# A change to a kernel

A Trainium2 kernel in raw Bass. Each change is traced through the code before it is run; then its result is given, and at the end why.

## The inputs

The reference program's inputs, by name, type and shape:

~~~text
x: float32 [4, 256, 128]
ctx_1024: float32 [4, 512, 128]
L0_attn_Wq: float32 [128, 128]
L0_attn_bq: float32 [128]
L0_attn_Wk: float32 [128, 128]
L0_attn_bk: float32 [128]
L0_attn_Wv: float32 [128, 128]
L0_attn_bv: float32 [128]
L0_attn_Wo: float32 [128, 128]
L0_attn_bo: float32 [128]
L0_xattn_Wq: float32 [128, 128]
L0_xattn_bq: float32 [128]
L0_xattn_Wk: float32 [128, 128]
L0_xattn_bk: float32 [128]
L0_xattn_Wv: float32 [128, 128]
L0_xattn_bv: float32 [128]
L0_ffn_Wr: float32 [8, 128]
L0_ffn_br: float32 [8]
L0_ffn_W1: float32 [8, 512, 128]
L0_ffn_b1: float32 [8, 512]
L0_ffn_W2: float32 [8, 128, 512]
L0_ffn_b2: float32 [8, 128]
~~~

## The kernel

This version passes the check below. Parts that the changes do not touch are left out, as marked.

~~~python
from contextlib import ExitStack
import concourse.bass as bass
from concourse import mybir
F32 = mybir.dt.float32
BF16 = mybir.dt.bfloat16
I32 = mybir.dt.int32
U32 = mybir.dt.uint32
ALU = mybir.AluOpType
ACT = mybir.ActivationFunctionType
AX = mybir.AxisListType
P = 128
B, S, D = 4, 256, 128
NT = S // P
TILES = B * NT
H = 16
DK = D // H
SK = 512
KT = SK // P
E, FF = 8, 512
FC = FF // P
PARTS = 3
STEP = 4
SHIFT = STEP * PARTS * DK
HOMES = ([(0, 3), (1, 4), (2,)], [(0,), (1,), (2,)])
STORES = [sum(len(homes) for homes in side) for side in HOMES]
PICKS = H
GROUP = 4
assert PARTS < STEP and SHIFT + PICKS <= P
VW = 32
EPS = 1e-5
DECAY = 0.25
REGION = B * S + P
ROWS = E * REGION + P
XW = D + 4
NOBODY = 1 << 20
FT = (B * S - E) // P + E
FT_OFTEN = FT - 2
FX = FT - E
EBITS, EWORD = 3, 8
RBITS, RWORD = 7, 3
FTE = -(-FX // EWORD) * EWORD
FTR = -(-FX // RWORD) * RWORD
FTP = max(FTE, FTR)
assert E <= 1 << EBITS and ROWS // P <= 1 << RBITS
ZBUF = 4
ONE2 = 0x3F803F80
TCOLS = S + 2 * E
SHUT = -1e30
CEIL = 1e30
UNITS = [(0, 0, 4), (0, 4, 4), (1, 0, 8), (0, 8, 4), (0, 12, 4), (1, 8, 8)]
NU = len(UNITS)
KBUF = 3
EBUF = 7
EARLY = 3
RESIDUAL = ("max", 2, 0)
START = [("proj", 0, 0), ("proj", 1, 0), ("rouse", 0, 0), ("ctx", 0, 0), ("ctx", 1, 0), ("ctx", 2, 0)]
LATER = [("max", 0, 0), ("max", 0, 1), ("rouse", 1, 2), ("max", 0, 2), ("rouse", 1, 2), ("max", 0, 3), ("rouse", 1, 2), ("max", 0, 4), ("rouse", 1, 2), ("shift", 0, 0), ("max", 0, 5),
         ("proj", 2, 0), ("exp", 0, 0), ("exp", 0, 1), ("exp", 0, 2), ("max", 1, 0), ("max", 1, 1),
         ("shift", 0, 1), ("pv", 0, 0), ("max", 1, 2), ("exp", 0, 3), ("exp", 0, 4), ("exp", 0, 5),
         ("shift", 1, 0), ("pv", 0, 1), ("max", 1, 3), ("max", 1, 4), ("ctx", 3, 0), ("max", 1, 5), ("exp", 1, 0),
         ("pv", 0, 2), ("pv", 0, 3), ("proj", 3, 0), ("max", 2, 0), ("max", 2, 1), ("shift", 1, 1), ("max", 2, 2),
         ("max", 2, 3), ("evac", 0, 0), ("max", 2, 4), ("shift", 2, 0), ("max", 2, 5), ("turn", 0, 0),
         ("exp", 1, 1), ("exp", 1, 2), ("exp", 1, 3), ("back", 0, 0), ("exp", 1, 4), ("exp", 1, 5), ("pv", 1, 0),
         ("exp", 2, 0), ("pv", 1, 1), ("max", 3, 0), ("shift", 2, 1), ("pv", 1, 2), ("out", 0, 0), ("pv", 1, 3),
         ("max", 3, 1), ("norm1", 0, 0), ("evac", 1, 0), ("exp", 2, 1), ("turn", 1, 0), ("exp", 2, 2),
         ("x1t", 0, 0), ("exp", 2, 3), ("exp", 2, 4), ("q2", 0, 0), ("exp", 2, 5), ("pv", 2, 0), ("relu", 0, 0),
         ("max", 3, 2), ("back", 1, 0), ("max", 3, 3), ("max", 3, 4), ("out", 1, 0), ("shift", 3, 0), ("pv", 2, 1),
         ("max", 3, 5), ("exp", 3, 0), ("pv", 2, 2), ("pv", 2, 3), ("norm1", 1, 0), ("evac", 2, 0), ("exp", 3, 1),
         ("shift", 3, 1), ("cross", 0, 0), ("turn", 2, 0), ("norm2", 0, 0), ("exp", 3, 2), ("x1t", 1, 0),
         ("exp", 3, 3), ("exp", 3, 4), ("q2", 1, 0), ("back", 2, 0), ("exp", 3, 5), ("pv", 3, 0), ("pv", 3, 1),
         ("relu", 1, 0), ("out", 2, 0), ("norm1", 2, 0), ("pv", 3, 2), ("x2t", 0, 0), ("pv", 3, 3), ("evac", 3, 0),
         ("cross", 1, 0), ("x1t", 2, 0), ("turn", 3, 0), ("q2", 2, 0), ("turn", 3, 1), ("route", 0, 0),
         ("back", 3, 0), ("back", 3, 1), ("out", 3, 0), ("norm2", 1, 0), ("norm1", 3, 0), ("relu", 2, 0),
         ("out", 3, 1), ("x1t", 3, 0), ("x2t", 1, 0), ("rank", 0, 0), ("norm1", 3, 1), ("cross", 2, 0),
         ("q2", 3, 0), ("x1t", 3, 1), ("route", 1, 0), ("norm2", 2, 0), ("q2", 3, 1), ("relu", 3, 0),
         ("rank", 1, 0), ("x2t", 2, 0), ("relu", 3, 1), ("route", 2, 0), ("cross", 3, 0), ("cross", 3, 1),
         ("norm2", 3, 0), ("rank", 2, 0), ("x2t", 3, 0), ("norm2", 3, 1), ("route", 3, 0), ("x2t", 3, 1),
         ("route", 3, 1), ("rank", 3, 0), ("rank", 3, 1), ("warm", 3, 18)]
def schedule():
    return START + LATER
def expert_schedule(first, past):
    out = [("gather", first, 0)]
    for i in range(first, past + 1):
        out += [("gather", i + 1, 0), ("up", i, 0), ("down", i - 1, 0)]
    return [p for p in out if first <= p[1] < past]
USES = {"proj": "mmm", "ctx": "mm", "max": "s", "shift": "m", "exp": "s", "back": "m", "out": "m",
        "x1t": "m", "q2": "m", "relu": "s", "cross": "m", "x2t": "m", "route": "m", "rank": "m",
        "gather": "m", "up": "s", "down": "m"}
def slots(order):
    at = {"s": 0, "m": 0}
    out = {}
    for piece in order:
        for j, ring in enumerate(USES.get(piece[0], "")):
            out[(*piece, j)] = (at[ring] % 2, at[ring] // 2)
            at[ring] += 1
    return out
def decoder_kernel(nc, xtok, xT, ctxT, wts, cols, rows, w1T, w2T, b1c, b2r, tables, out):
# ... lines 98 to 101 left out
    WQ, WK, WV, WO, XQ, XK, XV, WR = range(8)
    BQ, BK, XBQ, XBK, BV = range(5)
    BO, XBV, BR = range(3)
    q_dram = nc.dram_tensor("q_dram", [B, STORES[0], DK, H, S], BF16, kind="Internal").ap()
    k_dram = nc.dram_tensor("k_dram", [B, STORES[1], DK, H, S], BF16, kind="Internal").ap()
    sorted_dram = nc.dram_tensor("sorted_dram", [ROWS, XW], F32, kind="Internal").ap()
    with ExitStack() as ctx:
        def sb(name, shape, dt=F32):
            return ctx.enter_context(nc.sbuf_tensor(name, shape, dt))
        def psum(name, cols_):
            return ctx.enter_context(nc.psum_tensor(name, [P, cols_], F32))
        def sem(name):
            return ctx.enter_context(nc.semaphore(name))
# ... lines 115 to 124 left out
        def W(i):
            return w_sb[:, i * D:(i + 1) * D] if i < WR else w_sb[:, WR * D:WR * D + E]
        def R(i):
            return rows_sb[:, i * D:(i + 1) * D] if i < BR else rows_sb[:, BR * D:BR * D + E]
# ... lines 129 to 131 left out
        before = sb("before", [P, P], BF16)
# ... lines 133 to 163 left out
        x1 = sb("x1", [P, TILES, D])
        x1T = sb("x1T", [P, S])
        q2T = sb("q2T", [P, S])
        k2T = sb("k2T", [P, B, SK])
        v2 = sb("v2", [P, B, KT, D])
        sc2 = sb("sc2", [P, KT, S])
        x2 = sb("x2", [P, TILES, XW])
        x2T = sb("x2T", [P, S])
        lg = sb("lg", [P, NT, E])
        lgmax = sb("lgmax", [P, NT])
        hot = sb("hot", [P, NT, E])
        hotb = sb("hotb", [P, TILES, E], BF16)
        slotf = sb("slotf", [P, NT])
        regionb = sb("regionb", [1, E], BF16)
        slot32 = sb("slot32", [P, TILES], I32)
        total = sb("total", [1, E])
        more = sb("more", [1, E, E])
        ntile = sb("ntile", [1, E])
        ends = sb("ends", [1, E])
        past = sb("past", [1, FTP, E])
        past2 = sb("past2", [1, FTP, E])
        texp = sb("texp", [1, FTP])
        tfirst = sb("tfirst", [1, FTP])
        ntiles32 = sb("ntiles32", [1, 1], I32)
        eword = sb("eword", [1, FTE // EWORD])
# ... lines 189 to 197 left out
        xsT = [room[:, at + k * P:at + (k + 1) * P] for k in range(2)]
# ... lines 199 to 212 left out
        ps_o = psum("ps_o", 1024)
# ... lines 214 to 243 left out
        parts_ready = sem("parts_ready")
        mparts_ready = sem("mparts_ready")
        p_ready = sem("p_ready")
        pv_done = sem("pv_done")
        osb_ready = sem("osb_ready")
        turned = sem("turned")
        attn_ready = sem("attn_ready")
        x1_ready = sem("x1_ready")
        x2_ready = sem("x2_ready")
        hot_ready = sem("hot_ready")
        ranked = sem("ranked")
        blanked = sem("blanked")
        blank_ready = sem("blank_ready")
        placed = sem("placed")
        table_ready = sem("table_ready")
        ld_b2 = sem("ld_b2")
        ld_tab = sem("ld_tab")
        xt_full = [sem(f"xt_full{i}") for i in range(FT)]
        w1_full = [sem(f"w1_full{i}") for i in range(FT)]
        yo_ready = sem("yo_ready")
        vart_ready = sem("vart_ready")
        devt_ready = sem("devt_ready")
        done = sem("done")
        block = ctx.enter_context(nc.Block())
        def filled(eng, name, piece, j=0):
            slot, n = place[(*piece, j)]
            eng.wait_ge(ring[name][1][slot], n + 1)
            return ring[name][0][slot], ring[name][2][slot]
        def taken(eng, name, piece, j=0):
            slot, n = place[(*piece, j)]
            eng.wait_ge(ring[name][2][slot], n + 1)
        def vacant(pe, name, piece, j=0):
            slot, n = place[(*piece, j)]
            if n:
                pe.wait_ge(ring[name][2][slot], n)
            return ring[name][0][slot], ring[name][1][slot]
        def word_values(eng, words, k, bits, per_word, top):
            word = eng.value_load(words[0:1, k:k + 1], min_val=0, max_val=(1 << bits * per_word) - 1)
            return [((word >> bits * i) & ((1 << bits) - 1)).with_bounds(min_val=0, max_val=top)
                    for i in range(per_word)]
        def tile_experts(eng):
            return list(range(E)) + [e for k in range(FTE // EWORD) for e in word_values(eng, eword32, k, EBITS, EWORD, E - 1)]
        def of_expert(i, expert, n):
            return slice(expert * n, (expert + 1) * n) if i < E else bass.ds(expert * n, n)
        def tile_count(eng):
            return eng.value_load(ntiles32[0:1, 0:1], min_val=0, max_val=FX)
        def load_w1(eng, i, expert):
            eng.dma_start(w1_t[i].rearrange("p (a f) -> p a f", a=1),
                          w1T.rearrange("p (e f) -> p e f", e=E)[:, of_expert(i, expert, 1), :]).then_inc(w1_full[i], 16)
        def store(eng, b, w, i):
            for home in HOMES[w][i]:
                eng.dma_start((q_dram, k_dram)[w][b, home].rearrange("d h t -> h d t"), parts[:, b % 2, w, i, :])\
                    .then_inc(stored[b][w], 16)
        def halves(b):
            return 2 if b == 0 else 1
        def spread_rows(eng, b, w, half):
            n = H // halves(b)
            heads = slice(half * n, (half + 1) * n)
            eng.wait_ge(stored[b][w], 16 * STORES[w])
            for c in range(PARTS):
                block = c if w == 0 else 0
                eng.dma_start((qx, kx)[w][c:SHIFT:STEP, b, heads, :],
                              (q_dram, k_dram)[w][b, block:block + PARTS, :, heads, :].rearrange("i d h t -> (i d) h t"))\
                    .then_inc(spread[b][half], 16)
        span = B * SK // 2
        @block.sync
        def _(sp):
# ... lines 311 to 315 left out
            def pick_one_head(b):
                sp.dma_start(kx[SHIFT:SHIFT + PICKS, b, :, :].rearrange("r (u h) t -> r u (h t)", u=2).bitcast(F32),
                             tables[0:PICKS, NTAB:NTAB + H * S // 4].unsqueeze(1).to_broadcast([PICKS, 2, H * S // 4]))\
                    .then_inc(pick_rows[b], 16)
            for piece in order:
                kind, b, u = piece
                if kind == "proj":
# ... lines 323 to 347 left out
                    if b == 2:
                        sp.dma_start(b1_sb[:, :], b1c).then_inc(ld_ffn, 16)
                        sp.wait_ge(blank_ready, 1)
                        sp.dma_start(sorted_dram[E * REGION:, :], blank[:, :]).then_inc(blanked, 16)
                if kind == "exp" and 0 <= NU * (b - 2) + u < E:
                    e = NU * (b - 2) + u
                    filled(sp, "s", piece)
                    sp.dma_start(sorted_dram[e * REGION:(e + 1) * REGION, :].rearrange("(p n) w -> p n w", p=P),
                                 blank[:, :].unsqueeze(1).to_broadcast([P, REGION // P, XW])).then_inc(blanked, 16)
                if kind == "pv" and b == B - 1:
                    sp.wait_ge(pv_done, 4 * b + u + 1)
# ... lines 359 to 366 left out
            def load_tokens(i, at):
                sp.dma_start(xt[i], at).then_inc(xt_full[i], 16)
            sp.wait_ge(placed, 16 * TILES)
            for e in range(E):
                load_tokens(e, sorted_dram[e * REGION:e * REGION + P, :])
            sp.wait_ge(table_ready, 1)
            experts = tile_experts(sp)
            filled(sp, "s", ("exp", B - 1, NU - 1))
            sp.wait_ge(table_ready, 2)
            blocks = [n for k in range(FTR // RWORD) for n in word_values(sp, rword32, k, RBITS, RWORD, E * REGION // P)]
            for i in range(E, FT_OFTEN):
# ... lines 378 to 384 left out
        def _(pool):
            pool.dma_start(cols_sb[:, :], cols).then_inc(ld_cols, 16)
            signals = {}
            def own(ins, signal=pool_done):
                signals[signal.name] = signals.get(signal.name, 0) + 1
                ins.then_inc(signal, 1)
                pool.wait_ge(signal, signals[signal.name])
            slots_ = vx[:, :, :, :, :].rearrange("p b t h w -> p (b t h) w")
# ... lines 393 to 397 left out
                                   pattern=[[-1, P]], channel_multiplier=1))
            own(pool.affine_select(out=maskb[:, :, :], in_=maskb[:, :, :], compare_op=ALU.is_ge, fill=SHUT, base=0,
                                   pattern=[[0, 4], [-1, P]], channel_multiplier=1))
            own(pool.tensor_copy(identb[:, :], ident[:, :]), consts)
            pool.dma_start(rows_sb[:, :], rows.partition_broadcast(P)).then_inc(ld_rows, 16)
            pool.wait_ge(parts_ready, 8)
            for b in range(1, B):
                for x in (kx, qx):
                    own(pool.memset(x[:, b, :, :].bitcast(U32), 0), cleared_rest)
            own(pool.memset(blank[:, :], 0.0))
            own(pool.memset(blank[:, D:D + 1].bitcast(I32), NOBODY), blank_ready)
            own(pool.memset(mhalf[:, :], -0.5))
            own(pool.memset(x2[:, :, D:XW], 0.0))
            own(pool.iota(x2[:, :, D].bitcast(I32), pattern=[[P, TILES]], base=0, channel_multiplier=1))
            own(pool.memset(onesb[:, :], 1.0))
            own(pool.affine_select(out=before[:, :], in_=onesb[:, :], compare_op=ALU.is_gt, fill=0.0, base=0,
                                   pattern=[[1, P]], channel_multiplier=-1))
            pool.wait_ge(ld_tab, 32)
            own(pool.tensor_copy(regionb[:, :], region[0:1, :]), consts)
            pool.wait_ge(ld_x, 16)
            pool.wait_ge(ld_rows, 16)
            filled(pool, "s", RESIDUAL)
            own(pool.tensor_tensor(x_sb[:, :, :], x_sb[:, :, :],
                                   R(BO).unsqueeze(1).to_broadcast([P, TILES, D]), ALU.add), residual_ready)
            for kind, b, u in order:
# ... lines 423 to 428 left out
                if kind == "rank":
                    if b == 0:
                        pool.wait_ge(blanked, 16 * (E + 1))
                    pool.wait_ge(ranked, b + u + 1)
                    for n in [b * NT + t for t in tiles_of(b, u)]:
                        pool.indirect_dma_start(out=sorted_dram, out_offset=bass.IndirectOffsetOnAxis(ap=slot32[:, n:n + 1], axis=0),
                                                in_=x2[:, n, :], in_offset=None).then_inc(placed, 16)
            def write_tile(i):
                pool.wait_ge(yo_ready, i + 1)
                pool.indirect_dma_start(out=out, out_offset=bass.IndirectOffsetOnAxis(
                    ap=xt[i][:, D:D + 1].bitcast(I32), axis=0), in_=yo[i], in_offset=None,
                    bounds_check=B * S - 1, oob_is_err=False).then_inc(done, 16)
            def write_tiles(first, past):
                for i in range(first, past):
                    write_tile(i)
                pool.wait_ge(done, 16 * past)
            pool.wait_ge(table_ready, 1)
            count = tile_count(pool)
            write_tiles(*spans[0])
# ... lines 448 to 450 left out
        def _(act):
# ... lines 452 to 455 left out
            for piece in order:
# ... lines 457 to 494 left out
                if kind == "shift":
                    mt, free = filled(act, "m", piece)
                    for g in range(H // 2 // GROUP):
                        heads = slice(u * H // 2 + g * GROUP, u * H // 2 + (g + 1) * GROUP)
                        act.activation(qx[SHIFT:SHIFT + PICKS, b, heads, :],
                                       mt[SHIFT:SHIFT + PICKS, 0:S].unsqueeze(1).to_broadcast([PICKS, GROUP, S]), ACT.Copy)\
                            .then_inc(free if g else shifted[b], 1)
                if kind == "exp":
                    sc, free = filled(act, "s", piece)
                    k = NU * b + u
                    if k >= EBUF:
                        ob, ou = divmod(k - EBUF, NU)
                        act.wait_ge(pv_done, 4 * ob + (2 if ou < 3 else 4))
                    act.activation(es[:, k % EBUF, :], sc[:, :], ACT.Exp, scale=float(DK) ** -0.5).then_inc(free, 1)
                if kind == "evac":
                    act.wait_ge(pv_done, 4 * b + 4)
# ... lines 511 to 513 left out
                    act.activation(osb[:, 2:4, :], ps_o[:, 512:1024].rearrange("p (g q) -> p g q", g=2),
                                   ACT.Copy).then_inc(osb_ready, 1)
                if kind == "back":
                    at, free = filled(act, "m", piece)
                    qs = slice(tiles_of(b, u)[0] * P, (tiles_of(b, u)[-1] + 1) * P)
                    act.activation(attnT[:, qs], at[:, qs], ACT.Identity, bias=cols_sb[:, BV:BV + 1]).then_inc(free, 1)
                if kind == "x1t":
                    at, free = filled(act, "m", piece)
                    qs = slice(tiles_of(b, u)[0] * P, (tiles_of(b, u)[-1] + 1) * P)
                    act.activation(x1T[:, qs], at[:, qs], ACT.Copy).then_inc(free, 1)
                if kind == "q2":
                    at, free = filled(act, "m", piece)
                    qs = slice(tiles_of(b, u)[0] * P, (tiles_of(b, u)[-1] + 1) * P)
                    act.activation(q2T[:, qs], at[:, qs], ACT.Identity, bias=cols_sb[:, XBQ:XBQ + 1]).then_inc(free, 1)
                if kind == "relu":
                    at, free = filled(act, "s", piece)
                    ts = tiles_of(b, u)
                    act.activation(sc2[:, :, ts[0] * P:(ts[-1] + 1) * P],
                                   at[:, 0:KT * len(ts) * P].rearrange("p (k q) -> p k q", k=KT), ACT.Relu).then_inc(free, 1)
                if kind == "x2t":
                    at, free = filled(act, "m", piece)
                    qs = slice(tiles_of(b, u)[0] * P, (tiles_of(b, u)[-1] + 1) * P)
                    act.activation(x2T[:, qs], at[:, qs], ACT.Copy).then_inc(free, 1)
            act.activation(first_root[:, :], zero[:, :], ACT.Sqrt)
            act.wait_ge(table_ready, 1)
            experts = tile_experts(act)
            act.wait_ge(ld_ffn, 16 * (4 + 1))
            count = tile_count(act)
            def deviation(i):
                act.wait_ge(vart_ready, i + 1)
                act.activation(devt[:, i % ZBUF:i % ZBUF + 1], vart[:, i % ZBUF:i % ZBUF + 1], ACT.Sqrt)\
                    .then_inc(devt_ready, 1)
            def tiles(first, past):
                for piece in expert_schedule(first, past):
                    kind, i, _u = piece
                    if kind == "gather":
                        at, free = filled(act, "m", piece)
                        if i >= 2:
                            filled(act, "s", ("up", i - 2, 0))
                        act.activation(xsT[i % 2], at[:, 0:P], ACT.Copy).then_inc(free, 1)
                    if kind == "up":
                        if i - 2 >= first:
                            deviation(i - 2)
                        at, free = filled(act, "s", piece)
                        if i >= 2:
                            filled(act, "m", ("down", i - 2, 0))
                        for c in range(FC):
                            ins = act.activation(hT[i % 2][:, c * P:(c + 1) * P], at[:, c * P:(c + 1) * P], ACT.Relu,
                                                 bias=b1_sb[:, bass.ds(experts[i] * FC + c, 1) if i >= E else slice(i * FC + c, i * FC + c + 1)])
                        ins.then_inc(free, 1)
                for i in range(past - 2, past):
                    deviation(i)
            tiles(*spans[0])
            with act.If(count > FT_OFTEN - E):
                tiles(*spans[1])
        @block.tensor
        def _(pe):
            pe.wait_ge(ld_x0, 16)
            pe.wait_ge(ld_qk, 16)
            def keep_warm(times):
                for _i in range(times):
                    pe.matmul(ps_o[:, 0:512], identb[:, :], maskb[:, :, :], start=True, stop=True)
            for piece in order:
                kind, b, u = piece
                if kind == "proj":
                    if b:
                        pe.wait_ge(ld_xT[b // 2], 16)
                    xTb = xT_sb[:, b * S:(b + 1) * S]
                    for w in (WQ, WK):
                        y, full = vacant(pe, "m", piece, w)
                        pe.matmul(y[:, 0:S], W(w), xTb, start=True, stop=True).then_inc(full, 1)
                    if b == 0:
                        pe.wait_ge(ld_wv, 16)
# ... lines 587 to 590 left out
                if kind == "ctx":
# ... lines 592 to 594 left out
                    k2, full = vacant(pe, "m", piece, 0)
                    pe.matmul(k2[:, :], W(XK), cT, start=True, stop=True).then_inc(full, 1)
                    v, full = vacant(pe, "m", piece, 1)
                    for t in range(KT):
# ... lines 599 to 604 left out
                if kind == "max":
                    if u == 0:
                        pe.wait_ge(pick_rows[b], 16)
                    if u == 0 or b == 0 and u == NU // 2:
                        pe.wait_ge(spread[b][u // (NU // 2) if b == 0 else 0], 32 * PARTS)
                    sc, full = vacant(pe, "s", piece)
                    t, h0, _n = max_unit(u)
# ... lines 612 to 622 left out
                if kind == "warm":
                    pe.wait_ge(attn_ready, B + 1)
                    keep_warm(u)
                if kind == "shift":
# ... lines 627 to 685 left out
                if kind == "q2":
                    taken(pe, "m", ("x1t", b, u))
                    at, full = vacant(pe, "m", piece)
                    qs = slice(tiles_of(b, u)[0] * P, (tiles_of(b, u)[-1] + 1) * P)
                    pe.matmul(at[:, qs], W(XQ), x1T[:, qs], start=True, stop=True).then_inc(full, 1)
                if kind == "relu":
                    taken(pe, "m", ("q2", b, u))
# ... lines 693 to 722 left out
                if kind == "rank":
# ... lines 724 to 729 left out
                    at, full = vacant(pe, "m", piece)
                    def add(t, lhsT, rhs, start=False, stop=False):
                        return pe.matmul(at[:, t * E:(t + 1) * E], lhsT, rhs, start=start, stop=stop, skip_group_check=True)
                    last = [NT] if b * NT + ts[-1] == TILES - 1 else []
                    for t in ts:
                        add(t, onesb[0:1, :], regionb[0:1, :], start=(t == ts[0]))
                    for m in range(first):
                        for t in ts + last:
                            add(t, onesb[:, :], hotb[:, m, :])
                    pe.wait_ge(hot_ready, b + u + 1)
                    for t in ts + last:
                        for m in range(first, min(b * NT + t, TILES - 1)):
                            add(t, onesb[:, :], hotb[:, m, :])
                        if t < NT:
                            mm = add(t, before[:, :], hotb[:, b * NT + t, :], stop=(t == (ts + last)[-1]))
                        else:
                            mm = add(t, onesb[:, :], hotb[:, TILES - 1, :], stop=True)
                    mm.then_inc(full, 1)
            pe.wait_ge(ld_ffn, 16 * (4 + 1))
            pe.wait_ge(table_ready, 1)
            experts = tile_experts(pe)
            count = tile_count(pe)
            keep_warm(4)
            def tiles(first, past):
                for piece in expert_schedule(first, past):
                    kind, i, _u = piece
                    if kind == "gather":
                        pe.wait_ge(xt_full[i], 16)
                        at, full = vacant(pe, "m", piece)
                        pe.transpose(at[:, 0:P], xt[i][:, 0:D], ident[:, :]).then_inc(full, 1)
                    if kind == "up":
                        pe.wait_ge(w1_full[i], 16)
                        taken(pe, "m", ("gather", i, 0))
                        at, full = vacant(pe, "s", piece)
                        for c in range(FC):
                            mm = pe.matmul(at[:, c * P:(c + 1) * P], w1_t[i][:, c * P:(c + 1) * P], xsT[i % 2],
                                           start=True, stop=True)
                        mm.then_inc(full, 1)
                    if kind == "down":
                        taken(pe, "s", ("up", i, 0))
                        at, full = vacant(pe, "m", piece)
                        w2 = w2_sb[:, of_expert(i, experts[i], 1), :, :].rearrange("p a c d -> p (a c) d")
                        for c in range(FC):
                            mm = pe.matmul(at[:, 0:D], hT[i % 2][:, c * P:(c + 1) * P], w2[:, c, :],
                                           start=(c == 0), stop=(c == FC - 1))
                        mm.then_inc(full, 1)
            tiles(*spans[0])
            with pe.If(count > FT_OFTEN - E):
                tiles(*spans[1])
        @block.vector
        def _(v):
            link = [0]
            def mark(ins):
                link[0] += 1
                ins.then_inc(dve, 1)
                return link[0]
            def own(ins):
                v.wait_ge(dve, mark(ins))
            def variance(k, ts):
                for t in ts:
                    ins = v.bn_stats(stats[:, t, :], z[k][:, t, :])
                own(ins)
                for t in ts:
                    ins = v.bn_aggr(mv[:, k, t, :], stats[:, t, :])
                own(ins)
                some = slice(ts[0], ts[-1] + 1)
                v.tensor_scalar(var[:, k, some], mv[:, k, some, 1], EPS, None, ALU.add).then_inc(var_ready, 1)
            def normalise(k, dst, ts, ready):
                for t in ts:
                    ins = v.tensor_scalar(dst[:, t, :], z[k][:, t, :], mv[:, k, t, 0:1], rstd[:, k, t:t + 1],
                                          ALU.subtract, ALU.mult)
                ins.then_inc(ready, 1)
            v.memset(zero[:, :], 0.0).then_inc(zero_ready, 1)
            for x in (kx, qx):
                v.memset(x[:, 0, :, :].bitcast(U32), 0).then_inc(cleared, 1)
            for piece in order:
                kind, b, u = piece
                if kind == "proj":
# ... lines 808 to 812 left out
                    for w in range(2):
# ... lines 814 to 816 left out
                        v.scalar_tensor_tensor(out=rest[:, w, :], in0=y[:, 0:S], scalar=cols_sb[:, BQ + w:BQ + w + 1],
                                               in1=p[0], op0=ALU.add, op1=ALU.subtract).then_inc(free, 1)
                        taken(v, "m", piece, w)
                        v.tensor_copy(p[1], rest[:, w, :]).then_inc(parts_ready, 1)
                        v.wait_ge(parts_ready, 4 * b + 2 * w + 1)
                        v.tensor_tensor(p[2], rest[:, w, :], p[1], ALU.subtract).then_inc(parts_ready, 1)
                if kind == "ctx":
                    if b < EARLY:
                        v.wait_ge(ld_cols, 16)
                        k2, free = filled(v, "m", piece, 0)
                        v.tensor_scalar(k2T[:, b, :], k2[:, :], cols_sb[:, XBK:XBK + 1], None, ALU.add).then_inc(free, 1)
                    vp, free = filled(v, "m", piece, 1)
                    v.wait_ge(ld_rows, 16)
                    v.tensor_tensor(v2[:, b, :, :], vp[:, :].rearrange("p (k d) -> p k d", k=KT),
                                    R(XBV).unsqueeze(1).to_broadcast([P, KT, D]), ALU.add).then_inc(free, 1)
                if kind == "max":
                    sc, free = filled(v, "s", piece)
                    t, h0, n = max_unit(u)
                    ins = v.tensor_reduce(mx[:, b % 2, h0:h0 + n, t], sc[:, :].rearrange("p (h k) -> p h k", h=n), AX.X, ALU.max)
                    ins.then_inc(free, 1)
                    if u % (NU // 2) == NU // 2 - 1:
                        for last in (u - 1, u):
# ... lines 839 to 844 left out
                        v.scalar_tensor_tensor(out=mparts[:, b % 2, half, :, 1, :], in0=m, scalar=-1.0, in1=mparts[:, b % 2, half, :, 0, :],
                                               op0=ALU.mult, op1=ALU.subtract).then_inc(mparts_ready, 1)
                if kind == "exp":
                    v.wait_ge(ld_tab, 32)
# ... lines 849 to 854 left out
                if kind == "turn":
# ... lines 856 to 863 left out
                    for t in ts:
                        ins = v.tensor_tensor(attn[:, t, :].rearrange("p (h d) -> p h d", h=H), o[:, t, :, 0:DK],
                                              rden[:, t, :].unsqueeze(2).to_broadcast([P, H, DK]), ALU.mult)
                        if t != ts[-1]:
                            own(ins)
                    ins.then_inc(attn_ready, 1)
                if kind == "out":
                    y, free = filled(v, "m", piece)
# ... lines 872 to 876 left out
                    ins = v.tensor_tensor(z[0][:, some, :], y[:, 0:NT * D].rearrange("p (t d) -> p t d", t=NT)[:, some, :],
                                          x_sb[:, b * NT + ts[0]:b * NT + ts[-1] + 1, :], ALU.add)
                    ins.then_inc(free, 1)
                    taken(v, "m", piece)
                    variance(0, ts)
# ... lines 882 to 884 left out
                if kind == "cross":
# ... lines 886 to 891 left out
                    ins = v.tensor_tensor(z[1][:, some, :], y[:, 0:NT * D].rearrange("p (t d) -> p t d", t=NT)[:, some, :],
                                          x1[:, b * NT + ts[0]:b * NT + ts[-1] + 1, :], ALU.add)
                    ins.then_inc(free, 1)
                    taken(v, "m", piece)
                    variance(1, ts)
                if kind == "norm2":
                    v.wait_ge(rstd_ready, norm_at[("cross", b, u)])
                    normalise(1, x2[:, b * NT:(b + 1) * NT, 0:D], tiles_of(b, u), x2_ready)
                if kind == "route":
# ... lines 901 to 905 left out
                    v.tensor_tensor(lg[:, some, :], at[:, 0:NT * E].rearrange("p (t e) -> p t e", t=NT)[:, some, :],
                                    R(BR).unsqueeze(1).to_broadcast([P, len(ts), E]), ALU.add).then_inc(free, 1)
                    taken(v, "m", piece)
                    own(v.tensor_reduce(lgmax[:, some], lg[:, some, :], AX.X, ALU.max))
# ... lines 910 to 917 left out
                if kind == "rank":
                    at, free = filled(v, "m", piece)
                    ts = tiles_of(b, u)
                    some = slice(ts[0], ts[-1] + 1)
                    numbers = slice(b * NT + ts[0], b * NT + ts[-1] + 1)
                    ins = v.tensor_tensor(lg[:, some, :], at[:, 0:NT * E].rearrange("p (t e) -> p t e", t=NT)[:, some, :],
                                          hotb[:, numbers, :], ALU.mult)
                    if numbers.stop < TILES:
                        ins.then_inc(free, 1)
                        taken(v, "m", piece)
                    else:
                        own(ins)
                    own(v.tensor_reduce(slotf[:, some], lg[:, some, :], AX.X, ALU.add))
                    v.tensor_copy(slot32[:, numbers], slotf[:, some]).then_inc(ranked, 1)
                    if numbers.stop == TILES:
                        v.tensor_copy(total[:, :], at[0:1, NT * E:(NT + 1) * E]).then_inc(free, 1)
            taken(v, "m", ("rank", B - 1, NT - 1))
            own(v.tensor_tensor(more[:, :, :], total[:, :].unsqueeze(2).to_broadcast([1, E, E]),
                                fills.unsqueeze(1).to_broadcast([1, E, E]), ALU.is_gt))
            own(v.tensor_reduce(ntile[:, :], more[:, :, :], AX.X, ALU.add))
            own(v.tensor_tensor(more[:, :, :], lower, ntile[:, :].unsqueeze(1).to_broadcast([1, E, E]), ALU.mult))
            own(v.tensor_reduce(ends[:, :], more[:, :, :], AX.X, ALU.add))
            own(v.tensor_tensor(past[:, :, :], ends[:, :].unsqueeze(1).to_broadcast([1, FTP, E]), number, ALU.is_lt))
            own(v.tensor_reduce(texp[:, :], past[:, :, :], AX.X, ALU.add))
            own(v.tensor_tensor(past2[:, :, :], past[:, :, :], ntile[:, :].unsqueeze(1).to_broadcast([1, FTP, E]), ALU.mult))
            own(v.tensor_reduce(tfirst[:, :], past2[:, :, :], AX.X, ALU.add))
            own(v.scalar_tensor_tensor(out=past[:, :, 0], in0=texp[:, :], scalar=E - 1.0, in1=eplace,
                                       op0=ALU.min, op1=ALU.mult))
            own(v.tensor_reduce(eword[:, :], past[:, 0:FTE, 0].rearrange("p (k i) -> p k i", i=EWORD), AX.X, ALU.add))
            v.tensor_copy(ntiles32[:, :], ends[:, E - 1:E])
            v.tensor_copy(eword32[:, :], eword[:, :]).then_inc(table_ready, 1)
            own(v.scalar_tensor_tensor(out=tfirst[:, :], in0=texp[:, :], scalar=float(REGION // P), in1=tfirst[:, :],
                                       op0=ALU.mult, op1=ALU.subtract))
# ... lines 951 to 953 left out
            own(v.tensor_reduce(rword[:, :], tfirst[:, 0:FTR].rearrange("p (k i) -> p k i", i=RWORD), AX.X, ALU.add))
            v.tensor_copy(rword32[:, :], rword[:, :]).then_inc(table_ready, 1)
            v.wait_ge(table_ready, 2)
            v.wait_ge(ld_b2, 16)
            experts = tile_experts(v)
            def residual(i):
                v.wait_ge(xt_full[i], 16)
                return v.tensor_tensor(xres[i % 2], xt[i][:, 0:D],
                                       b2_sb[:, of_expert(i, experts[i], 1), :].rearrange("p a d -> p (a d)"), ALU.add)
            def normalise_tile(i):
                k = i % ZBUF
                v.wait_ge(devt_ready, i + 1)
                own(v.reciprocal(rstdt[:, k:k + 1], devt[:, k:k + 1]))
                v.tensor_scalar(yo[i], zt[k], mvt[:, k, 0:1], rstdt[:, k:k + 1], ALU.subtract, ALU.mult)\
                    .then_inc(yo_ready, 1)
            def tiles(first, past):
                own(residual(first))
                for piece in expert_schedule(first, past):
                    kind, i, _u = piece
                    if kind == "down":
                        if i - 1 >= first:
                            normalise_tile(i - 1)
                        at, free = filled(v, "m", piece)
                        k = i % ZBUF
                        v.tensor_tensor(zt[k], at[:, 0:D], xres[i % 2], ALU.add).then_inc(free, 1)
                        taken(v, "m", piece)
                        own(v.bn_stats(st[i % 2], zt[k]))
                        own(v.bn_aggr(mvt[:, k, :], st[i % 2]))
                        v.tensor_scalar(vart[:, k:k + 1], mvt[:, k, 1:2], EPS, None, ALU.add).then_inc(vart_ready, 1)
                        if i + 1 < past:
                            own(residual(i + 1))
                normalise_tile(past - 1)
            count = tile_count(v)
            tiles(*spans[0])
            with v.If(count > FT_OFTEN - E):
                tiles(*spans[1])
NTAB = S + 3 * E + E * E + FTP * E + 2 * FTP
def shape_tables(np):
    late = np.arange(S)[None, :] - np.arange(P)[:, None]
    decay = np.where(late >= 0, np.maximum(late, 1).astype(np.float64) ** -DECAY, 0.0)
    e = np.arange(E)
    flat = [E - e, REGION * e, np.where(e > 0, P * e, NOBODY), (e[None, :] <= e[:, None]).ravel(),
            np.repeat(np.arange(FTP) + 1, E),
            1 << EBITS * (np.arange(FTP) % EWORD), 1 << RBITS * (np.arange(FTP) % RWORD)]
    flat = np.concatenate(flat)
    tables = np.concatenate([decay, np.broadcast_to(flat, (P, flat.size))], axis=1).astype(np.float32)
    pick = np.arange(P)[:, None] % (H // 2) == np.arange(H // 2)[None, :]
    pick = np.repeat(np.where(pick, ONE2, 0).astype(np.uint32), S // 2, axis=1).view(np.float32)
    return np.concatenate([tables, pick], axis=1)
def tiles_of(b, u):
    return [u] if b == B - 1 else list(range(NT))
def max_unit(u):
    half, k = divmod(u, NU // 2)
    return (0, 8 * half, 8) if k == 0 else (1, 8 * half + 4 * (k - 1), 4)
def where(kt, h):
    for k, (t, h0, n) in enumerate(UNITS):
        if t == kt and h0 <= h < h0 + n:
            return k, (h - h0) * (S - kt * P)
def kernel(**inputs):
# ... lines 1013 to 1032 left out
    for name, v in arrays.items():
        arrays[name] = np.ascontiguousarray(v)
        args.append(nc.dram_tensor(name, v.shape, mybir.dt.from_np(v.dtype), kind="ExternalInput").ap())
    args.append(nc.dram_tensor("out", (B * S, D), F32, kind="ExternalOutput").ap())
# ... lines 1037 to 1040 left out
~~~

## The check

Each version is built for the chip and then run in the instruction-level simulator with its race detector on. The run must end, and the outputs must be finite and agree with the reference within bounds. A version can fail by a data race, a semaphore race, a deadlock, NaN or inf, wrong values, a read of memory that it has not written, or a refusal by the build. The simulator fills memory that was never written with NaN and refuses most reads of bytes that still belong to an earlier tile.

## Change 1, to the kernel above

~~~diff
--- before.py
+++ after.py
@@ -52,6 +52,7 @@
 KBUF = 3
 EBUF = 7
 EARLY = 3
+SORTED = 2
 RESIDUAL = ("max", 2, 0)
 START = [("proj", 0, 0), ("proj", 1, 0), ("rouse", 0, 0), ("ctx", 0, 0), ("ctx", 1, 0), ("ctx", 2, 0)]
 LATER = [("max", 0, 0), ("max", 0, 1), ("rouse", 1, 2), ("max", 0, 2), ("rouse", 1, 2), ("max", 0, 3), ("rouse", 1, 2), ("max", 0, 4), ("rouse", 1, 2), ("shift", 0, 0), ("max", 0, 5),
@@ -71,18 +72,28 @@
          ("relu", 1, 0), ("out", 2, 0), ("norm1", 2, 0), ("pv", 3, 2), ("x2t", 0, 0), ("pv", 3, 3), ("evac", 3, 0),
          ("cross", 1, 0), ("x1t", 2, 0), ("turn", 3, 0), ("q2", 2, 0), ("turn", 3, 1), ("route", 0, 0),
          ("back", 3, 0), ("back", 3, 1), ("out", 3, 0), ("norm2", 1, 0), ("norm1", 3, 0), ("relu", 2, 0),
-         ("out", 3, 1), ("x1t", 3, 0), ("x2t", 1, 0), ("rank", 0, 0), ("norm1", 3, 1), ("cross", 2, 0),
-         ("q2", 3, 0), ("x1t", 3, 1), ("route", 1, 0), ("norm2", 2, 0), ("q2", 3, 1), ("relu", 3, 0),
-         ("rank", 1, 0), ("x2t", 2, 0), ("relu", 3, 1), ("route", 2, 0), ("cross", 3, 0), ("cross", 3, 1),
-         ("norm2", 3, 0), ("rank", 2, 0), ("x2t", 3, 0), ("norm2", 3, 1), ("route", 3, 0), ("x2t", 3, 1),
-         ("route", 3, 1), ("rank", 3, 0), ("rank", 3, 1), ("warm", 3, 18)]
+         ("out", 3, 1), ("x1t", 3, 0), ("x2t", 1, 0), ("rank", 0, 0), ("norm1", 3, 1), ("cross", 2, 0), ("mark", 0, 0),
+         ("q2", 3, 0), ("x1t", 3, 1), ("route", 1, 0), ("norm2", 2, 0), ("q2", 3, 1), ("perm", 0, 0), ("relu", 3, 0),
+         ("rank", 1, 0), ("x2t", 2, 0), ("relu", 3, 1), ("mark", 1, 0), ("route", 2, 0), ("cross", 3, 0), ("cross", 3, 1),
+         ("norm2", 3, 0), ("rank", 2, 0), ("perm", 1, 0), ("x2t", 3, 0), ("norm2", 3, 1), ("mark", 2, 0), ("route", 3, 0), ("x2t", 3, 1),
+         ("route", 3, 1), ("rank", 3, 0), ("rank", 3, 1), ("perm", 2, 0),
+         ("mark", 3, 0), ("mark", 3, 1), ("perm", 3, 0), ("perm", 3, 1), ("warm", 3, 2)]
 def schedule():
     return START + LATER
 def expert_schedule(first, past):
-    out = [("gather", first, 0)]
+    out = []
+    if first < SORTED:
+        out = [("sorted", i, 0) for i in range(SORTED)] + [("up", 0, 0)]
+        for i in range(1, SORTED):
+            out += [("up", i, 0), ("down", i - 1, 0)]
+        out.append(("down", SORTED - 1, 0))
+        first = SORTED
+    out.append(("gather", first, 0))
     for i in range(first, past + 1):
-        out += [("gather", i + 1, 0), ("up", i, 0), ("down", i - 1, 0)]
-    return [p for p in out if first <= p[1] < past]
+        out += [("gather", i + 1, 0), ("up", i, 0)]
+        if i > first:
+            out.append(("down", i - 1, 0))
+    return [p for p in out if p[1] < past]
 USES = {"proj": "mmm", "ctx": "mm", "max": "s", "shift": "m", "exp": "s", "back": "m", "out": "m",
         "x1t": "m", "q2": "m", "relu": "s", "cross": "m", "x2t": "m", "route": "m", "rank": "m",
         "gather": "m", "up": "s", "down": "m"}
@@ -173,7 +184,9 @@
         lgmax = sb("lgmax", [P, NT])
         hot = sb("hot", [P, NT, E])
         hotb = sb("hotb", [P, TILES, E], BF16)
-        slotf = sb("slotf", [P, NT])
+        slotf = sb("slotf", [P, TILES])
+        places = sb("places", [P, P])
+        onehot = sb("onehot", [P, TILES, SORTED, P])
         regionb = sb("regionb", [1, E], BF16)
         slot32 = sb("slot32", [P, TILES], I32)
         total = sb("total", [1, E])
@@ -253,6 +266,9 @@
         hot_ready = sem("hot_ready")
         ranked = sem("ranked")
         blanked = sem("blanked")
+        marked = sem("marked")
+        sorted_ready = sem("sorted_ready")
+        xs_ready = sem("xs_ready")
         blank_ready = sem("blank_ready")
         placed = sem("placed")
         table_ready = sem("table_ready")
@@ -407,6 +423,8 @@
             own(pool.memset(blank[:, :], 0.0))
             own(pool.memset(blank[:, D:D + 1].bitcast(I32), NOBODY), blank_ready)
             own(pool.memset(mhalf[:, :], -0.5))
+            own(pool.iota(places[:, :].bitcast(I32), pattern=[[1, P]], base=0, channel_multiplier=0))
+            own(pool.tensor_copy(places[:, :], places[:, :].bitcast(I32)))
             own(pool.memset(x2[:, :, D:XW], 0.0))
             own(pool.iota(x2[:, :, D].bitcast(I32), pattern=[[P, TILES]], base=0, channel_multiplier=1))
             own(pool.memset(onesb[:, :], 1.0))
@@ -535,10 +553,8 @@
                     qs = slice(tiles_of(b, u)[0] * P, (tiles_of(b, u)[-1] + 1) * P)
                     act.activation(x2T[:, qs], at[:, qs], ACT.Copy).then_inc(free, 1)
             act.activation(first_root[:, :], zero[:, :], ACT.Sqrt)
-            act.wait_ge(table_ready, 1)
-            experts = tile_experts(act)
             act.wait_ge(ld_ffn, 16 * (4 + 1))
-            count = tile_count(act)
+            experts = list(range(E))
             def deviation(i):
                 act.wait_ge(vart_ready, i + 1)
                 act.activation(devt[:, i % ZBUF:i % ZBUF + 1], vart[:, i % ZBUF:i % ZBUF + 1], ACT.Sqrt)\
@@ -546,7 +562,13 @@
             def tiles(first, past):
                 for piece in expert_schedule(first, past):
                     kind, i, _u = piece
+                    if kind == "sorted":
+                        act.wait_ge(sorted_ready, 1)
+                        act.activation(xsT[i % 2], ps_o[:, 512 + i * P:512 + (i + 1) * P], ACT.Copy).then_inc(xs_ready, 1)
                     if kind == "gather":
+                        if i == SORTED:
+                            act.wait_ge(table_ready, 1)
+                            experts.extend(tile_experts(act)[E:])
                         at, free = filled(act, "m", piece)
                         if i >= 2:
                             filled(act, "s", ("up", i - 2, 0))
@@ -564,7 +586,7 @@
                 for i in range(past - 2, past):
                     deviation(i)
             tiles(*spans[0])
-            with act.If(count > FT_OFTEN - E):
+            with act.If(tile_count(act) > FT_OFTEN - E):
                 tiles(*spans[1])
         @block.tensor
         def _(pe):
@@ -745,21 +767,34 @@
                         else:
                             mm = add(t, onesb[:, :], hotb[:, TILES - 1, :], stop=True)
                     mm.then_inc(full, 1)
+                if kind == "perm":
+                    pe.wait_ge(marked, b + u + 1)
+                    pe.wait_ge(attn_ready, B + 1)
+                    for n in [b * NT + t for t in tiles_of(b, u)]:
+                        for e in range(SORTED):
+                            mm = pe.matmul(ps_o[:, 512 + e * P:512 + (e + 1) * P], x2[:, n, 0:D], onehot[:, n, e, :],
+                                           start=(n == 0 and e == 0), stop=(n == TILES - 1), skip_group_check=True)
+                    if n == TILES - 1:
+                        mm.then_inc(sorted_ready, 1)
             pe.wait_ge(ld_ffn, 16 * (4 + 1))
-            pe.wait_ge(table_ready, 1)
-            experts = tile_experts(pe)
-            count = tile_count(pe)
-            keep_warm(4)
+            experts = list(range(E))
             def tiles(first, past):
                 for piece in expert_schedule(first, past):
                     kind, i, _u = piece
                     if kind == "gather":
+                        if i == SORTED:
+                            pe.wait_ge(table_ready, 1)
+                            experts.extend(tile_experts(pe)[E:])
+                            keep_warm(3)
                         pe.wait_ge(xt_full[i], 16)
                         at, full = vacant(pe, "m", piece)
                         pe.transpose(at[:, 0:P], xt[i][:, 0:D], ident[:, :]).then_inc(full, 1)
                     if kind == "up":
                         pe.wait_ge(w1_full[i], 16)
-                        taken(pe, "m", ("gather", i, 0))
+                        if i < SORTED:
+                            pe.wait_ge(xs_ready, i + 1)
+                        else:
+                            taken(pe, "m", ("gather", i, 0))
                         at, full = vacant(pe, "s", piece)
                         for c in range(FC):
                             mm = pe.matmul(at[:, c * P:(c + 1) * P], w1_t[i][:, c * P:(c + 1) * P], xsT[i % 2],
@@ -774,7 +809,7 @@
                                            start=(c == 0), stop=(c == FC - 1))
                         mm.then_inc(full, 1)
             tiles(*spans[0])
-            with pe.If(count > FT_OFTEN - E):
+            with pe.If(tile_count(pe) > FT_OFTEN - E):
                 tiles(*spans[1])
         @block.vector
         def _(v):
@@ -927,10 +962,16 @@
                         taken(v, "m", piece)
                     else:
                         own(ins)
-                    own(v.tensor_reduce(slotf[:, some], lg[:, some, :], AX.X, ALU.add))
-                    v.tensor_copy(slot32[:, numbers], slotf[:, some]).then_inc(ranked, 1)
+                    own(v.tensor_reduce(slotf[:, numbers], lg[:, some, :], AX.X, ALU.add))
+                    v.tensor_copy(slot32[:, numbers], slotf[:, numbers]).then_inc(ranked, 1)
                     if numbers.stop == TILES:
                         v.tensor_copy(total[:, :], at[0:1, NT * E:(NT + 1) * E]).then_inc(free, 1)
+                if kind == "mark":
+                    for n in [b * NT + t for t in tiles_of(b, u)]:
+                        for e in range(SORTED):
+                            ins = v.tensor_scalar(onehot[:, n, e, :], places[:, :], slotf[:, n:n + 1], float(-e * REGION),
+                                                  ALU.subtract, ALU.is_equal)
+                    ins.then_inc(marked, 1)
             taken(v, "m", ("rank", B - 1, NT - 1))
             own(v.tensor_tensor(more[:, :, :], total[:, :].unsqueeze(2).to_broadcast([1, E, E]),
                                 fills.unsqueeze(1).to_broadcast([1, E, E]), ALU.is_gt))
@@ -971,8 +1012,9 @@
                 for piece in expert_schedule(first, past):
                     kind, i, _u = piece
                     if kind == "down":
-                        if i - 1 >= first:
-                            normalise_tile(i - 1)
+                        for j in range(0 if first == 0 and i == SORTED else i - 1, i):
+                            if j >= first and (first or i >= SORTED):
+                                normalise_tile(j)
                         at, free = filled(v, "m", piece)
                         k = i % ZBUF
                         v.tensor_tensor(zt[k], at[:, 0:D], xres[i % 2], ALU.add).then_inc(free, 1)
~~~

### Trace

1. The diff in order.
 - `SORTED = 2`: a constant.
 - `LATER` gains five `mark` and five `perm` pieces; the closing `warm` drops from 18 to 2.
 - `expert_schedule`: tiles 0 and 1 lose `gather`, gain `sorted`, and their ups and downs come first.
 - SBUF: `slotf` grows to [P, TILES]; `places` [P, P] and `onehot` [P, 8, 2, 128] are new.
 - Semaphores `marked`, `sorted_ready`, `xs_ready`.
 - Pool: iota and a cast into `places`.
 - Act: the `table_ready` wait moves to `gather` 2; `sorted` copies `ps_o[:, 512+i*P:...]` to `xsT`.
 - PE: `perm` matmuls into `ps_o` columns 512 to 767; `up` waits on `xs_ready`; `keep_warm` moves.
 - Vector: `slotf` indexed by `numbers`; `mark` writes `onehot`; `normalise_tile` is delayed for tile 0.

2. Schedule. With first = 0 the list is sorted0, sorted1, up0, up1, down0, down1, gather2, gather3, up2, gather4, up3, down2, gather5, up4, down3, and so on. At the end, `[p for p in out if p[1] < past]` removes gather and up at 13 and leaves down 12, since i = 13 emits `("down", 12, 0)`. For a second span starting at 13, the `if i > first` guard does what the old lower filter did. `mark`, `perm` and `sorted` are not in `USES`, so `USES.get(piece[0], "")` gives them no ring slots.

3. `places`. Iota writes 0..127 as int32 along the free axis, and `own` waits. `pool.tensor_copy(places[:, :], places[:, :].bitcast(I32))` converts in place, each element over its own four bytes, and `own` waits again. Does Vector wait for this? Pool later issues the `x_sb` add signalled by `residual_ready`, after those waits. Vector reads `x_sb` in `out`, which must be ordered after that Pool write; the wait itself is among the lines left out. Every `out` precedes `mark(0,0)`, apart from nothing: `out(3,1)` is earlier too. The order is thus inherited.

4. `mark` arithmetic. The piece computes `(places - slotf) == -e*REGION`, true when slot = e*1152 + place. The rank matmul adds `regionb` = 1152e = 9e·128; at e = 7 that is 63·128, exact in bf16. `before` is one where column > row, so it counts earlier tokens. The values are small integers, exact in fp32. A token of rank 128 or more matches no place in 0..127, as it should for the first tile. Operands are SBUF fp32 with one [P,1] pointer and one immediate, all from partition 0.

5. Is `slotf` stale for `mark`? The Trainium skill's VectorE page warns that a [P,1] statistic used as the next instruction's scalar can be stale without a semaphore. Here `own(v.tensor_reduce(slotf[:, numbers], ...))` waits on `dve` before going on. For b = 3 the columns are 6 and 7, each written by its own `rank`, and both ranks precede both marks. No column is reused, so there is no write after read.

6. Counts. Marks come as (0,0),(1,0),(2,0),(3,0),(3,1), so `marked` is 1,2,3,4,5, and `perm` waits `b + u + 1` with the same numbers. Only the last of a piece's four instructions increments; Vector is a strict FIFO, and `normalise` signals in that form.

7. `perm` reads `x2[:, n, 0:D]`. Written by norm2, signalled by `x2_ready`. PE has to read `x2` in `x2t` first, and each x2t(b,u) stands before perm(b,u) in the order. Besides, each mark follows its norm2 on Vector: norm2(2,0) before mark(2,0), norm2(3,1) before mark(3,1). Ordered.

8. PSUM bank. `ps_o` has 1024 fp32 columns, two banks; columns 512 to 767 lie in the second. The earlier users are pv, evac and turn. `pe.wait_ge(attn_ready, B + 1)` needs five turns, all earlier in the order, and turn consumes what evac wrote, so evac has finished. All pv pieces are also earlier on PE.

9. Accumulation. Does e = 1 lose its start? Start is set only at n = 0, e = 0. The skill's PSUM page says a first matmul clears the bits of the whole 2 KiB bank over the written quadrants. With 128 output partitions every quadrant is cleared, so the first e = 1 matmul overwrites columns 640 to 767 and later ones add. A start on e = 1 would have wiped e = 0's bits; its absence is right. `keep_warm` starts in columns 0 to 511, the other bank, and cannot clear these bits. Output [D, P] is the transposed sorted tile `xsT` needs.

10. `sorted`. `sorted_ready` rises once, on the last matmul (n = 7, e = 1); matmuls complete in program order, so e = 0 is finished too. Act waits 1, copies twice, and `xs_ready` reaches 1, 2. PE up0 waits 1 and up1 waits 2. PE then writes rings and the other bank of `ps_o`, so Act's read meets no PE write.

11. `xsT` reuse. Gather2 on Act overwrites `xsT[0]` after `filled(act, "s", ("up", 0, 0))`, gather3 overwrites `xsT[1]` after up1. `xsT` aliases `room`, whose layout is left out; all attention work precedes `sorted_ready`, while the scatters read `x2` and `slot32`.

12. Ring order and deadlock. Ring m after the ranks: d0, d1, g2, g3, g4, d2, g5, d3. d0 and d1 need the two rank slots freed by Vector. g2 needs d0 freed, g3 needs d1 freed, g4 needs g2 freed by Act, d2 needs g3. Act runs g2, g3, then up2 with `deviation(0)` (needs `vart_ready` 1), g4, then up3 with `deviation(1)` (needs 2).

13. Can Vector block Act? At down 1, `(first or i >= SORTED)` is false, so nothing is normalised and down1 frees its slot. Had it waited for devt there, g3 and thus up2 would be stuck; the delay prevents this. At down 2, range(0, 2) normalises 0 and 1, needing `devt_ready` 2, which Act gives at the head of up3 after g4, and g4 asks nothing of down2. At down 3, range(2, 3) needs deviation(2) at up4, after g5, which needs g4 freed. At down 12 it is tile 11; tile 12 follows the loop. `zt` has four buffers and holds two pending at most here.

14. Moved table reads. Tiles 0 and 1 use `experts = list(range(E))`. At gather 2 both engines wait `table_ready` and extend the list, so index 8 is ready before up 8. Vector's table work runs before its downs and depends on rank, not on Act. Vector's `residual(0)` waits `xt_full[0]`, fed by SP and Pool. `tile_count` in the `If` comes after that wait. The perms follow a consistent linear order, so no wait points forward.

15. Space. Growth is 8192 + 512 + 24 bytes per partition. The total cannot be formed, as many allocations are left out; that stays a modest risk.

16. Weighing. No fault was found. The riskiest new access is the shared-bank accumulation in `ps_o` and Act's read of it, closed by the single start at n = 0, e = 0 and by `mm.then_inc(sorted_ready, 1)`. The delayed normalise closes the likely deadlock. The unseen SBUF total and `room` layout are what remains. The forecast is a pass.

Verdict before the run: it passes the check (chance of passing: 84 in 100).

### Result

The version passed the check.

## Why change 1 passed

A near version deadlocked:

~~~text
DeadlockException: Deadlock detected!
simulate(): machine quiescent with 14 timeline(s) still parked — deadlock:
  Core 0: ACT waits for PE, PE waits for ACT.
  The program has branches, so an instruction said to be still to come may never run.
  Core 0: ACT is stuck at I-817 (EventSemaphore, just before kernel.py:575): m_full1 (Sem105) is 35 and must be >= 36. PE I-2176 (Matmult, kernel.py:791) would add 1, but PE is stuck at it; 12 more instructions would add to it.
  Core 0: PE is stuck at I-2176 (Matmult, kernel.py:791): m_free1 (Sem107) is 34 an
~~~

From that version to this one:

~~~diff
--- before.py
+++ after.py
@@ -1013,6 +1013,7 @@
                     kind, i, _u = piece
                     if kind == "down":
-                        if i - 1 >= first:
-                            normalise_tile(i - 1)
+                        for j in range(0 if first == 0 and i == SORTED else i - 1, i):
+                            if j >= first and (first or i >= SORTED):
+                                normalise_tile(j)
                         at, free = filled(v, "m", piece)
                         k = i % ZBUF
~~~

The place most likely to break is Vector's wait for the deviation of tile 0, because tiles 0 and 1 now run up and down before any `gather`. Counting ring m through `USES`, 68 uses come before the expert tiles, so down 1 is slot 1, n = 34, and gather 3 is slot 1, n = 35.

The near version called `normalise_tile(0)` at down 1, before the add that frees down 1's slot. It waits for `devt_ready` 1, which Act gives only at up 2, after its gather 3 copy. That copy needs PE's transpose, and the transpose needs the slot back.

The message fits: `m_full1` is 35 and must be 36, `m_free1` stays at 34, and PE is stuck at the Matmult I-2176. The printed part names ACT and PE only; Vector as the link between them is read from the code.

In this version `(first or i >= SORTED)` skips the call at down 1. The slot is freed, gather 3 and up 2 run, and `range(0 if first == 0 and i == SORTED else i - 1, i)` normalises tiles 0 and 1 at down 2. The deciding rule, from the code: a slot must be freed before any wait that its next user has to satisfy.

On a chip. No chip run of this version is shown, and a pass in the simulator leaves that open.

The trace in hindsight. Step 13 decided it: it named the cycle through g3 and up2 that the near run shows.

Step 6 is false in "the last of a piece's four instructions": (3,0) and (3,1) have one tile each, so two instructions; the `marked` counts still hold.

Step 3 rested on a left-out wait for `residual_ready`, step 8 on the left-out body of `turn`, step 11 on the layout of `room`, and step 2 on the left-out spans. The pass settles, for the simulator, the doubts about the SBUF total, the `room` aliasing and the inherited order of `places`.

To carry over. When pieces of a software pipeline are moved ahead of others in a two-slot ring, check that each consumer frees its slot before it waits for a signal that another engine gives only after the slot's next user.
